# A change to a kernel

A Trainium2 kernel in raw Bass. Each change is traced through the code before it is run; then its result is given, and at the end why.

## The inputs

From the reference program:

~~~python
kernel_name = 'mk_vit_tower_d2_tok_img256_r4_b7e58d'
~~~

The reference program's inputs, by name, type and shape:

~~~text
x: float32 [8, 3, 128, 128]
L0_tok_Wp: float32 [768, 64]
L0_tok_bp: float32 [64]
L0_tok_W1: float32 [2, 64]
L0_tok_b1: float32 [64]
L0_tok_W2: float32 [64, 64]
L0_tok_b2: float32 [64]
L0_attn_gamma: float32 [64]
L0_attn_beta: float32 [64]
L0_attn_Wq: float32 [64, 256]
L0_attn_Wk: float32 [64, 256]
L0_attn_Wv: float32 [64, 256]
L0_attn_Wg: float32 [64, 256]
L0_attn_bg: float32 [256]
L0_attn_Wo: float32 [256, 64]
L0_attn_bo: float32 [64]
L0_ffn_Wr: float32 [64, 64]
L0_ffn_br: float32 [64]
L0_ffn_W1: float32 [64, 64, 128]
L0_ffn_b1: float32 [64, 128]
L0_ffn_W2: float32 [64, 128, 64]
L0_ffn_b2: float32 [64, 64]
L1_attn_W1: float32 [64, 64]
L1_attn_W2: float32 [64, 64]
L1_attn_bias: float32 [64]
L1_attn_memory_weights: float32 [41, 64]
L1_ffn_route_id: int32 [64]
L1_ffn_Wi: float32 [128, 64]
L1_ffn_bi: float32 [128]
L1_ffn_Wr: float32 [2, 16, 128, 128]
L1_ffn_br: float32 [2, 16, 128]
L1_ffn_Ws: float32 [2, 1, 128, 128]
L1_ffn_bs: float32 [2, 1, 128]
L1_ffn_Wo: float32 [64, 128]
L1_ffn_bo: float32 [64]
~~~

## The kernel

This version passes the check below.

~~~python
from contextlib import ExitStack
import concourse.bass as bass
from concourse import mybir
F32 = mybir.dt.float32
F32R = mybir.dt.float32r
BF16 = mybir.dt.bfloat16
I32 = mybir.dt.int32
U32 = mybir.dt.uint32
ALU = mybir.AluOpType
ACT = mybir.ActivationFunctionType
AX = mybir.AxisListType
P = 128
B, CH, IMG, PATCH = 8, 3, 128, 16
NP = IMG // PATCH
T = NP * NP
N = B * T
J = N // P
TJ = T // J
D = 64
HEADS, HC = 8, 32
E, HID = 64, 128
TAPS = 40
PAIRS = TAPS // 2 + 1
NL, NE = 2, 16
EPS = 1e-5
SCALE = 1.0 / (HC ** 0.5) / (T ** 0.5)
KP = CH * PATCH
POS = dict(grid=(3, N), pos_w1=(3, D))
EARLY = dict(ident=(P, P), fold=(P, D), pos_w2=(D + 2, D), gamma=(P, 1), beta=(P, 1),
             bg=(P, HEADS), expert_no=(P, E), off_head=(D, D), part_no=(P, 1), bo_row=(P, D))
LATE = dict(route=(P, T), wr=(D + 1, E), b1_t=(HID, E), b2e=(E, D), w2c=(P, D), mw_t=(P, PAIRS + 1), w1c=(D, D),
            bias_row=(P, D), wi_t=(D, HID), bi=(HID, 1), bs=(HID, NL), ws=(HID, NL * HID), br=(NE, NL * HID),
            wo2_t=(HID, D), bo2_row=(P, D))
KB = CH * PATCH * PATCH // P
PAIR_BANKS = (3, 5, 6, 4, 1, 7)
RING = len(PAIR_BANKS)
FFN_BANKS = (7, 0)
GATE_STEP = 2
TURN_STEP = 2
PEELED = 2
WARM = (0, 0, 0, 0, 0, 0, 0, 0, 0, 0, 0, 0, 0, 0, 0, 0, 0)
def build_tower(nc, I, out):
    with ExitStack() as ctx:
        def sb(name, shape, dt=F32):
            return ctx.enter_context(nc.sbuf_tensor(name, shape, dt))
        def sem(name):
            return ctx.enter_context(nc.semaphore(name))
        bank = [ctx.enter_context(nc.psum_tensor(f"bank{i}", [P, 512], F32)) for i in range(8)]
        gates_dram = nc.dram_tensor("gates_dram", (E, N), F32, kind="Internal")
        pos_table = sb("pos_table", [3, N + D])
        early = sb("early", [P, sum(c for _, c in EARLY.values())])
        late = sb("late", [P, sum(c for _, c in LATE.values())])
        def part(tile, table, name):
            at = 0
            for n, (rows, cols) in table.items():
                if n == name:
                    return tile[0:rows, at:at + cols]
                at += cols
        ident = part(early, EARLY, "ident")
        fold = part(early, EARLY, "fold")
        grid = part(pos_table, POS, "grid")
        pos_w1 = part(pos_table, POS, "pos_w1")
        pos_w2 = part(early, EARLY, "pos_w2")
        gamma = part(early, EARLY, "gamma")
        beta = part(early, EARLY, "beta")
        bg = part(early, EARLY, "bg")
        expert_no = part(early, EARLY, "expert_no")
        off_head = part(early, EARLY, "off_head")
        part_no = part(early, EARLY, "part_no")[0:NE]
        bo_row = part(early, EARLY, "bo_row")
        route = part(late, LATE, "route").bitcast(I32)
        wr = part(late, LATE, "wr")
        b1_t = part(late, LATE, "b1_t")
        b2e = part(late, LATE, "b2e")
        w2c = part(late, LATE, "w2c")
        mw_t = part(late, LATE, "mw_t")
        w1c = part(late, LATE, "w1c")
        bias_row = part(late, LATE, "bias_row")
        wi_t = part(late, LATE, "wi_t")
        bi = part(late, LATE, "bi")
        bs = part(late, LATE, "bs")
        ws = part(late, LATE, "ws")
        br = part(late, LATE, "br").rearrange("e (l o) -> e l o", l=NL)
        wo2_t = part(late, LATE, "wo2_t")
        bo2_row = part(late, LATE, "bo2_row")
        wide = sb("wide", [P, 8 * N])
        patches = wide[:, 0:KB * N].rearrange("p (k n) -> p k n", k=KB)
        wp = sb("wp", [P, KB, D])
        zeros = sb("zeros", [P, N], BF16)
        pos_hid = sb("pos_hid", [D + 2, N])
        room = sb("room", [P, 5 * TJ * D])
        emb_half = room[:, 9 * N:10 * N]
        h0b = sb("h0b", [P, J, D])
        h1 = sb("h1", [P, J, D])
        h2b = sb("h2b", [P, J, D])
        h3b = sb("h3b", [P, J, D])
        h4 = sb("h4", [P, J, D])
        stats = sb("stats", [P, J, 6])
        mean_var = sb("mean_var", [P, J, 2])
        std = sb("std", [P, J])
        rstd = sb("rstd", [P, J])
        eps = sb("eps", [P, 2])
        table_turn = sb("table_turn", [P, 2])
        centred = sb("centred", [P, J, D])
        xn = sb("xn", [P, J, D])
        mn_t = sb("mn_t", [P, 2, P])
        neg_bg = sb("neg_bg", [P, HEADS])
        w_qkvg = sb("w_qkvg", [P, 4, HEADS, D])
        q4 = room[:, 0 * N:2 * N].rearrange("p (l h b) -> p l h b", l=TJ, h=HEADS)
        k4 = room[:, 2 * N:4 * N].rearrange("p (l h b) -> p l h b", l=TJ, h=HEADS)
        v4 = room[:, 4 * N:6 * N].rearrange("p (l h b) -> p l h b", l=TJ, h=HEADS)
        gexp = sb("gexp", [P, HEADS, TJ, B])
        g4 = sb("g4", [P, HEADS, TJ, B])
        vt = room[0:D, 6 * N:10 * N].rearrange("p (l c) -> p l c", l=TJ)
        sm = sb("sm", [D, D])
        sm_max = sb("sm_max", [D, 1])
        sm_bias = sb("sm_bias", [D, 1])
        sm_exp = sb("sm_exp", [D, D])
        sm_sum = sb("sm_sum", [D, 1])
        sm_rec = sb("sm_rec", [D, 1])
        att = sb("att", [D, D])
        att_t = sb("att_t", [D, D])
        o4 = gexp
        wo_diag = sb("wo_diag", [P, HEADS, J * D])
        x2_one = sb("x2_one", [D + 1, N])
        x_ab = sb("x_ab", [P, 2, N], F32R)
        w1_raw = sb("w1_raw", [P, E // 2, HID])
        w1_hl = sb("w1_hl", [P, E, HID], F32R)
        w2e = sb("w2e", [HID, E, D])
        top8 = sb("top8", [P, J, 8])
        top_i = sb("top_i", [P, J, 8], U32)
        top_f = sb("top_f", [P, 2, J])
        gap = sb("gap", [P, J])
        gap_exp = sb("gap_exp", [P, J])
        gate_sum = sb("gate_sum", [P, J])
        gate = sb("gate", [P, 2, J])
        chosen = sb("chosen", [P, 2, J, E])
        comb = sb("comb", [P, J, E])
        gates_sb = room[:, 0:RING * N].rearrange("p (i n) -> p i n", i=RING)
        c_t = room[0:D, 9 * N:10 * N]
        hb = wide[:, 0:4 * N].rearrange("p (u n) -> p u n", u=4)
        prod = wide[:, 4 * N:6 * N].rearrange("p (i n) -> p i n", i=2)
        half = sb("half", [P, N])
        mw_rel = sb("mw_rel", [P, PAIRS])
        wc = sb("wc", [P, PAIRS, D])
        w_total = sb("w_total", [D, D])
        xp = sb("xp", [P, B + N])
        total = sb("total", [D, B])
        route_f = sb("route_f", [P, NP, B])
        route_x = sb("route_x", [P, N])
        mask_t = sb("mask_t", [NE, N])
        wr_t = w1_raw
        ws_t = sb("ws_t", [HID, NL, HID])
        x4_t = room[0:D, 8 * N:9 * N]
        hf = wide[:, 4 * N:7 * N].rearrange("p (l n) -> p l n", l=NL + 1)
        hm = wide[:, 0:4 * N].rearrange("p (u n) -> p u n", u=4)
        dma = {n: sem("dma_" + n) for n in ("pos", "early", "late", "wp", "qkvg", "wo", "w2e", "wr_t", "gates_out", "out")}
        dma_x = [sem(f"dma_x{k}") for k in range(KB // 2)]
        dma_gates = [sem(f"dma_gates{u}") for u in range(RING)]
        dma_w1 = [sem(f"dma_w1_{k}") for k in range(8)]
        zeroed = sem("zeroed")
        pool_step = sem("pool_step")
        dve_step = sem("dve_step")
        act_step = sem("act_step")
        pos_made = sem("pos_made")
        pos_relu = sem("pos_relu")
        emb_made = sem("emb_made")
        emb_kept = sem("emb_kept")
        tok_made = sem("tok_made")
        var_ready = sem("var_ready")
        std_ready = sem("std_ready")
        x_norm = sem("x_norm")
        x1_turned = sem("x1_turned")
        mn_a = sem("mn_a")
        mn_b = sem("mn_b")
        proj_made = sem("proj_made")
        proj_act = sem("proj_act")
        score_made = sem("score_made")
        vt_made = sem("vt_made")
        vt_act = sem("vt_act")
        vt_dve = sem("vt_dve")
        sm_bias_ready = sem("sm_bias_ready")
        sm_exp_ready = sem("sm_exp_ready")
        att_ready = sem("att_ready")
        att_turned = sem("att_turned")
        att_t_ready = sem("att_t_ready")
        o_made = sem("o_made")
        o_gated = sem("o_gated")
        h1_made = sem("h1_made")
        x2_turned = sem("x2_turned")
        x2_kept = sem("x2_kept")
        x_split = sem("x_split")
        x_high = sem("x_high")
        ws_kept = sem("ws_kept")
        logit_made = sem("logit_made")
        table_step = sem("table_step")
        gap_ready = sem("gap_ready")
        gap_exp_ready = sem("gap_exp_ready")
        comb_ready = sem("comb_ready")
        c_turned = sem("c_turned")
        c_kept = sem("c_kept")
        w1_split = sem("w1_split")
        h_made = sem("h_made")
        h_relu = sem("h_relu")
        out_made = sem("out_made")
        prod_ready = sem("prod_ready")
        acc_ready = sem("acc_ready")
        logits_read = sem("logits_read")
        t3_made = sem("t3_made")
        x3_turned = sem("x3_turned")
        xp_top = sem("xp_top")
        xp_low = sem("xp_low")
        total_ready = sem("total_ready")
        wc_ready = sem("wc_ready")
        conv_made = sem("conv_made")
        conv_kept = sem("conv_kept")
        t4_made = sem("t4_made")
        x4_turned = sem("x4_turned")
        x4_kept = sem("x4_kept")
        mask_ready = sem("mask_ready")
        ffn_made = sem("ffn_made")
        ffn_relu = sem("ffn_relu")
        hm_ready = sem("hm_ready")
        hm_used = sem("hm_used")
        t5_made = sem("t5_made")
        h4_ready = sem("h4_ready")
        h_kept = sem("h_kept")
        h1_kept = sem("h1_kept")
        block = ctx.enter_context(nc.Block())
        @block.sync
        def _(sp):
            sp.dma_start(wp[:, :, :], I["wp"]).then_inc(dma["wp"], 16)
            for k in range(KB // 2):
                sp.dma_start(patches[:, 2 * k:2 * k + 2, :], I["patches"][:, 2 * k:2 * k + 2, :]).then_inc(dma_x[k], 16)
            sp.dma_start(early[:, :], I["early"]).then_inc(dma["early"], 16)
            sp.dma_start(w_qkvg[:, :, :, :], I["qkvg"]).then_inc(dma["qkvg"], 16)
            def load_w1(k):
                if k >= 4:
                    sp.wait_ge(w1_split, k - 3)
                for r in range(2):
                    sp.dma_start(w1_raw[r * D:(r + 1) * D, (k % 4) * 8:(k % 4 + 1) * 8, :],
                                 I["w1"][:, 8 * k:8 * k + 8, :]).then_inc(dma_w1[k], 16)
            for k in range(4):
                load_w1(k)
            sp.dma_start(wo_diag[:, :, :], I["wo_diag"]).then_inc(dma["wo"], 16)
            sp.dma_start(late[:, :], I["late"]).then_inc(dma["late"], 16)
            sp.dma_start(w2e[:, :, :], I["w2e"]).then_inc(dma["w2e"], 16)
            for k in range(4, 8):
                load_w1(k)
            def spread(i, u, used):
                if used is not None:
                    sp.wait_ge(prod_ready, used)
                sp.dma_start(gates_sb[:, u, :], gates_dram.ap()[bass.ds(i * 2, 2), :].unsqueeze(1).to_broadcast([2, D, N])).then_inc(dma_gates[u], 16)
            sp.wait_ge(c_kept, 1)
            sp.dma_start(gates_dram.ap(), c_t[:, :]).then_inc(dma["gates_out"], 16)
            sp.wait_ge(dma["gates_out"], 16)
            for i in range(RING):
                spread(i, i, None)
            sp.wait_ge(w1_split, 8)
            sp.dma_start(wr_t[:, :, :], I["wr_t"]).then_inc(dma["wr_t"], 16)
            with sp.Fori(1, E // 2 // RING) as g:
                for u in range(RING):
                    spread(g * RING + u, u, g * RING + (u - RING + 1))
            for i in range(E // 2 // RING * RING, E // 2):
                spread(i, i % RING, i - RING + 1)
            sp.wait_ge(h4_ready, 1)
            sp.dma_start(out, h4[:, :, :]).then_inc(dma["out"], 16)
            sp.wait_ge(dma["out"], 16)
        @block.gpsimd
        def _(pool):
            steps = [0]
            def kept(ins):
                steps[0] += 1
                ins.then_inc(pool_step, 1)
                pool.wait_ge(pool_step, steps[0])
            filled = [0]
            def fill(tile, value):
                filled[0] += 1
                nc.gpsimd.memset(tile, value).then_inc(zeroed, 1)
                pool.wait_ge(zeroed, filled[0])
            fill(zeros[:, :], 0.0)
            fill(pos_hid[D:D + 2, :], 1.0)
            fill(eps[:, 0:1], EPS)
            fill(eps[:, 1:2], EPS * EPS)
            fill(x2_one[D:D + 1, :], 1.0)
            fill(xp[D:P, 0:B], 0.0)
            def split_w1(k):
                es = slice(k * E // 8, (k + 1) * E // 8)
                raw = slice((k % 4) * 8, (k % 4 + 1) * 8)
                pool.wait_ge(dma_w1[k], 32)
                kept(nc.gpsimd.tensor_scalar(w1_hl[:, es, :], w1_raw[:, raw, :], 1.0, 0.0, ALU.mult, ALU.add))
                nc.gpsimd.tensor_tensor(w1_hl[D:P, es, :], w1_raw[D:P, raw, :], w1_hl[D:P, es, :].bitcast(F32),
                                        ALU.subtract).then_inc(w1_split, 1)
                pool.wait_ge(w1_split, k + 1)
            pool.wait_ge(dma["late"], 16)
            kept(nc.gpsimd.tensor_tensor(mw_rel[:, :], mw_t[:, 0:PAIRS], mw_t[:, PAIRS:PAIRS + 1].to_broadcast([P, PAIRS]), ALU.subtract))
            kept(nc.gpsimd.tensor_tensor(wc[:, :, :], mw_rel[:, :].unsqueeze(2).to_broadcast([P, PAIRS, D]),
                                         w2c.unsqueeze(1).to_broadcast([P, PAIRS, D]), ALU.mult))
            kept(nc.gpsimd.tensor_copy(wc[0:D, 0, :], w1c))
            nc.gpsimd.tensor_tensor(w_total[:, :], mw_t[0:D, PAIRS:PAIRS + 1].to_broadcast([D, D]), w2c[0:D],
                                    ALU.mult).then_inc(wc_ready, 1)
            pool.wait_ge(wc_ready, 1)
            for k in range(8):
                split_w1(k)
        @block.scalar
        def _(act):
            A = nc.scalar.activation
            def root(n, scale, which):
                act.wait_ge(var_ready, J * (n + 1))
                A(std[:, :], mean_var[:, :, 1], ACT.Sqrt, bias=eps[:, which:which + 1], scale=scale).then_inc(std_ready, 1)
            def load_table(func, k):
                A(table_turn[:, k:k + 1], eps[:, 0:1], func).then_inc(table_step, 1)
            act.dma_start(pos_table[:, :], I["pos"]).then_inc(dma["pos"], 16)
            act.wait_ge(zeroed, 6)
            load_table(ACT.Sqrt, 0)
            act.wait_ge(pos_made, 1)
            A(pos_hid[0:D, :], bank[3][0:D, :], ACT.Relu).then_inc(pos_relu, 1)
            act.wait_ge(emb_made, 1)
            A(emb_half[:, :], bank[0][:, :], ACT.Copy).then_inc(emb_kept, 1)
            root(0, 1.0 + EPS, 1)
            load_table(ACT.Exp, 1)
            act.wait_ge(x1_turned, 1)
            A(mn_t[:, :, :].rearrange("p q n -> p (q n)"), bank[4][:, 0:2 * P], ACT.Identity, bias=beta, scale=gamma).then_inc(mn_a, 1)
            act.wait_ge(x_norm, 1)
            for h in range(HEADS):
                act.wait_ge(proj_made, 1 + h // 4)
                A(gexp[:, h, :, :].rearrange("p l b -> p (l b)"), bank[6 + h // 4][:, (h % 4) * P:(h % 4 + 1) * P], ACT.Exp,
                  bias=neg_bg[:, h:h + 1], scale=-1.0).then_inc(proj_act, 1)
            for m, dst in enumerate((q4, k4, v4)):
                for r in range(2):
                    act.wait_ge(proj_made, 3 + 2 * m + r)
                    A(dst[:, :, 4 * r:4 * r + 4, :].rearrange("p l h b -> p h l b"),
                      bank[2 * m + r][:, :].rearrange("p (h l b) -> p h l b", h=4, b=B), ACT.Copy).then_inc(proj_act, 1)
            act.wait_ge(sm_bias_ready, 1)
            A(sm_exp[:, :], sm[:, :], ACT.Exp, bias=sm_bias[:, 0:1], scale=SCALE, accum_out=sm_sum[:, 0:1]).then_inc(sm_exp_ready, 1)
            for k in (0, 2):
                act.wait_ge(vt_made, k + 1)
                A(vt[:, 4 * k:4 * k + 4, :].rearrange("p l c -> p (l c)"), bank[1 + k][0:D, :], ACT.Copy).then_inc(vt_act, 1)
            act.wait_ge(table_step, 1)
            load_table(ACT.Sqrt, 0)
            root(1, 1.0, 0)
            act.wait_ge(table_step, 2)
            load_table(ACT.Exp, 1)
            act.wait_ge(x_norm, 2)
            A(h1[:, :, :].rearrange("p j d -> p (j d)"), bank[3][:, 0:J * D], ACT.Copy).then_inc(h1_kept, 1)
            act.wait_ge(x2_turned, 1)
            A(x2_one[0:D, :], bank[4][0:D, :], ACT.Copy).then_inc(x2_kept, 1)
            A(x_ab[0:D, 0, :], bank[4][0:D, :], ACT.Copy).then_inc(x_high, 1)
            act.wait_ge(dma["late"], 16)
            def relu(e, u, pairs_out):
                act.wait_ge(h_made, e + 1)
                if pairs_out is not None:
                    act.wait_ge(out_made, pairs_out)
                A(hb[:, u, :], bank[(0, 2)[u % 2]][:, :], ACT.Relu, bias=b1_t[:, bass.ds(e, 1)]).then_inc(h_relu, 1)
            for e in range(4 * PEELED):
                if e == GATE_STEP:
                    act.wait_ge(gap_ready, 1)
                    A(gap_exp[:, :], gap[:, :], ACT.Exp).then_inc(gap_exp_ready, 1)
                if e == 2 * TURN_STEP + 1:
                    act.wait_ge(c_turned, 1)
                    A(c_t[:, :], bank[1][0:D, :], ACT.Copy).then_inc(c_kept, 1)
                relu(e, e % 4, e // 2 - 1 if e >= 4 else None)
            with act.Fori(PEELED, E // 4) as g:
                for u in range(4):
                    relu(g * 4 + u, u, g * 2 + (u // 2 - 1))
            act.wait_ge(table_step, 3)
            load_table(ACT.Sqrt, 0)
            root(2, 1.0, 0)
            act.wait_ge(x3_turned, 1)
            A(xp[0:D, 0:N], bank[1][0:D, :], ACT.Copy).then_inc(xp_top, 1)
            act.wait_ge(conv_made, 1)
            A(half[:, :], bank[2][:, :], ACT.Copy).then_inc(conv_kept, 1)
            root(3, 1.0, 0)
            act.wait_ge(x4_turned, 1)
            A(x4_t[:, :], bank[5][0:D, :], ACT.Copy).then_inc(x4_kept, 1)
            act.wait_ge(ffn_made, 1)
            A(hf[:, 0, :], bank[6][:, :], ACT.Relu, bias=bi[:, 0:1]).then_inc(ffn_relu, 1)
            for l in range(NL):
                act.wait_ge(hm_used, (l + 1) * NE)
                A(hf[:, l + 1, :], bank[FFN_BANKS[l]][:, :], ACT.Relu, bias=bs[:, l:l + 1]).then_inc(ffn_relu, 1)
        @block.vector
        def _(dve):
            V = nc.vector
            steps = [0]
            def count(ins):
                steps[0] += 1
                ins.then_inc(dve_step, 1)
            def settle():
                dve.wait_ge(dve_step, steps[0])
            def kept(ins):
                count(ins)
                settle()
            def res(b):
                return bank[b][:, 0:J * D].rearrange("p (j d) -> p j d", j=J)
            def keep(n, b, bias, dst):
                V.tensor_tensor(dst[:, :, :], res(b), bias.unsqueeze(1).to_broadcast([P, J, D]), ALU.add).then_inc(h_kept, 1)
            def layer_norm(n, src, dst):
                for j in range(J):
                    count(V.bn_stats(stats[:, j, :], src[:, j, :]))
                settle()
                for j in range(J):
                    V.bn_aggr(mean_var[:, j, :], stats[:, j, :]).then_inc(var_ready, 1)
                dve.wait_ge(var_ready, J * (n + 1))
                kept(V.tensor_tensor(centred[:, :, :], src, mean_var[:, :, 0:1].to_broadcast([P, J, D]), ALU.subtract))
                dve.wait_ge(std_ready, n + 1)
                kept(V.reciprocal(rstd[:, :], std[:, :]))
                V.tensor_tensor(dst, centred[:, :, :], rstd[:, :].unsqueeze(2).to_broadcast([P, J, D]), ALU.mult).then_inc(x_norm, 1)
            dve.wait_ge(dma["early"], 16)
            kept(V.tensor_scalar(neg_bg[:, :], bg, -1.0, None, ALU.mult))
            dve.wait_ge(tok_made, 1)
            layer_norm(0, res(2), xn[:, :, :])
            keep(0, 2, bo_row, h0b)
            dve.wait_ge(proj_act, HEADS)
            kept(V.tensor_scalar(gexp[:, :, :, :], gexp[:, :, :, :], 1.0, None, ALU.add))
            count(V.reciprocal(g4[:, :, :, :], gexp[:, :, :, :]))
            dve.wait_ge(score_made, 1)
            kept(V.tensor_tensor(sm[:, :], bank[0][0:D, 0:D], off_head, ALU.add))
            kept(V.tensor_reduce(sm_max[:, :], sm[:, :], AX.X, ALU.max))
            V.tensor_scalar(sm_bias[:, :], sm_max[:, :], -SCALE, None, ALU.mult).then_inc(sm_bias_ready, 1)
            dve.wait_ge(sm_exp_ready, 1)
            kept(V.reciprocal(sm_rec[:, :], sm_sum[:, :]))
            V.tensor_scalar(att[:, :], sm_exp[:, :], sm_rec[:, 0:1], None, ALU.mult).then_inc(att_ready, 1)
            for k in (1, 3):
                dve.wait_ge(vt_made, k + 1)
                V.tensor_copy(vt[:, 4 * k:4 * k + 4, :].rearrange("p l c -> p (l c)"), bank[1 + k][0:D, :]).then_inc(vt_dve, 1)
            dve.wait_ge(att_turned, 1)
            V.tensor_copy(att_t[:, :], bank[0][0:D, D:2 * D]).then_inc(att_t_ready, 1)
            for k in range(2):
                dve.wait_ge(o_made, k + 1)
                ls = slice(8 * k, 8 * k + 8)
                V.tensor_tensor(o4[:, :, ls, :], bank[(7, 1)[k]][:, :].rearrange("p (l h b) -> p h l b", h=HEADS, b=B),
                                g4[:, :, ls, :], ALU.mult).then_inc(o_gated, 1)
            dve.wait_ge(h1_made, 1)
            dve.wait_ge(x1_turned, 1)
            layer_norm(1, res(3), xn[:, :, :])
            dve.wait_ge(x2_turned, 1)
            kept(V.tensor_copy(x_ab[D:P, 1, :], bank[4][D:P, :]))
            V.tensor_tensor(x_ab[D:P, 0, :], bank[4][D:P, :], x_ab[D:P, 1, :].bitcast(F32), ALU.subtract).then_inc(x_split, 1)
            dve.wait_ge(x2_kept, 1)
            dve.wait_ge(x_high, 1)
            V.tensor_tensor(x_ab[0:D, 1, :], x2_one[0:D, :], x_ab[0:D, 0, :].bitcast(F32), ALU.subtract).then_inc(x_split, 1)
            dve.wait_ge(logit_made, 1)
            for j in range(J):
                count(V.max(top8[:, j, :], bank[7][:, j * E:(j + 1) * E]))
            settle()
            V.tensor_tensor(gap[:, :], top8[:, :, 1], top8[:, :, 0], ALU.subtract).then_inc(gap_ready, 1)
            for j in range(J):
                V.max_index(top_i[:, j, :], top8[:, j, :], bank[7][:, j * E:(j + 1) * E]).then_inc(logits_read, 1)
            dve.wait_ge(logits_read, J)
            kept(V.tensor_copy(top_f[:, :, :].rearrange("p k j -> p j k"), top_i[:, :, 0:2]))
            kept(V.tensor_tensor(chosen[:, :, :, :], top_f[:, :, :].unsqueeze(3).to_broadcast([P, 2, J, E]),
                                 expert_no.unsqueeze(1).unsqueeze(1).to_broadcast([P, 2, J, E]), ALU.is_equal))
            dve.wait_ge(gap_exp_ready, 1)
            kept(V.tensor_scalar(gate_sum[:, :], gap_exp[:, :], 1.0, None, ALU.add))
            kept(V.reciprocal(gate[:, 0, :], gate_sum[:, :]))
            kept(V.tensor_tensor(gate[:, 1, :], gate[:, 0, :], gap_exp[:, :], ALU.mult))
            kept(V.tensor_tensor(chosen[:, :, :, :], chosen[:, :, :, :], gate[:, :, :].unsqueeze(3).to_broadcast([P, 2, J, E]), ALU.mult))
            V.tensor_tensor(comb[:, :, :], chosen[:, 0, :, :], chosen[:, 1, :, :], ALU.add).then_inc(comb_ready, 1)
            def gated(i, u, times, k):
                dve.wait_ge(out_made, i + 1)
                dve.wait_ge(dma_gates[u], times * 16)
                V.tensor_tensor(prod[:, k, :], bank[PAIR_BANKS[u]][:, :], gates_sb[:, u, :], ALU.mult).then_inc(prod_ready, 1)
            def summed(i, k):
                dve.wait_ge(prod_ready, i + 1)
                dve.wait_ge(acc_ready, i)
                V.tensor_tensor(half[:, :], half[:, :], prod[:, k, :], ALU.add).then_inc(acc_ready, 1)
            gated(0, 0, 1, 0)
            dve.wait_ge(prod_ready, 1)
            V.tensor_copy(half[:, :], prod[:, 0, :]).then_inc(acc_ready, 1)
            for i in range(1, RING):
                gated(i, i, 1, i % 2)
                summed(i, i % 2)
            with dve.Fori(1, E // 2 // RING) as g:
                for u in range(RING):
                    gated(g * RING + u, u, g + 1, u % 2)
                    summed(g * RING + u, u % 2)
            for i in range(E // 2 // RING * RING, E // 2):
                gated(i, i % RING, i // RING + 1, i % 2)
                if i < E // 2 - 1:
                    summed(i, i % 2)
            dve.wait_ge(t3_made, 1)
            layer_norm(2, res(0), xn[:, :, :])
            keep(2, 0, bias_row, h2b)
            dve.wait_ge(x3_turned, 1)
            V.tensor_copy(xp[D:P, B:B + N], bank[1][D:P, :]).then_inc(xp_low, 1)
            dve.wait_ge(xp_top, 1)
            V.tensor_reduce(total[:, :], xp[0:D, 0:N].rearrange("p (t b) -> p b t", b=B), AX.X, ALU.add).then_inc(total_ready, 1)
            dve.wait_ge(dma["late"], 16)
            kept(V.tensor_copy(route_f[:, :, :], route.rearrange("p (b y) -> p y b", b=B)))
            kept(V.tensor_copy(route_x[:, :].rearrange("p (y x b) -> p y x b", y=NP, b=B),
                               route_f[:, :, :].unsqueeze(2).to_broadcast([P, NP, NP, B])))
            V.tensor_scalar(mask_t[:, :], route_x[0:NE, :], part_no, None, ALU.is_equal).then_inc(mask_ready, 1)
            V.tensor_tensor(ws_t[:, :, :], ws.rearrange("p (l o) -> p l o", l=NL), ident.unsqueeze(1).to_broadcast([P, NL, P]),
                            ALU.add).then_inc(ws_kept, 1)
            dve.wait_ge(t4_made, 1)
            layer_norm(3, res(3), xn[:, :, :])
            keep(3, 3, bo2_row, h3b)
            for l in range(NL):
                dve.wait_ge(ffn_relu, l + 1)
                for e in range(NE):
                    n = l * NE + e
                    if n >= 4:
                        dve.wait_ge(hm_used, n - 3)
                    V.scalar_tensor_tensor(hm[:, n % 4, :], route_x[:, :], float(e), hf[:, l, :], ALU.is_equal, ALU.mult).then_inc(hm_ready, 1)
            dve.wait_ge(t5_made, 1)
            V.tensor_copy(h4[:, :, :], res(1)).then_inc(h4_ready, 1)
        @block.tensor
        def _(pe):
            mm = nc.tensor.matmul
            def keep_warm(n, b=5):
                for _ in range(n):
                    mm(bank[b][:, :], zeros[:, 0:P], zeros[:, :], start=True, stop=True)
            def turn_twice(dst, made):
                for j in range(J):
                    for r in range(2):
                        last = mm(bank[dst][r * D:(r + 1) * D, j * P:(j + 1) * P], xn[:, j, :], ident, start=True, stop=True)
                last.then_inc(made, 1)
            pe.wait_ge(zeroed, 1)
            keep_warm(WARM[0])
            pe.wait_ge(dma["wp"], 16)
            for k in range(KB):
                if k == 2:
                    pe.wait_ge(dma["pos"], 16)
                    mm(bank[3][0:D, :], pos_w1, grid, start=True, stop=True).then_inc(pos_made, 1)
                if k % 2 == 0:
                    pe.wait_ge(dma_x[k // 2], 16)
                r = k % 2
                last = mm(bank[0][r * D:(r + 1) * D, :], wp[:, k, :], patches[:, k, :], start=(k < 2), stop=(k >= KB - 2))
            last.then_inc(emb_made, 1)
            pe.wait_ge(dma["early"], 16)
            pe.wait_ge(pos_relu, 1)
            pe.wait_ge(zeroed, 2)
            keep_warm(WARM[1])
            pe.wait_ge(emb_kept, 1)
            for j in range(J):
                dst = bank[2][:, j * D:(j + 1) * D]
                mm(dst, pos_hid[:, j * P:(j + 1) * P], pos_w2, start=True, stop=False)
                last = mm(dst, emb_half[:, j * P:(j + 1) * P], fold, start=False, stop=True)
            last.then_inc(tok_made, 1)
            keep_warm(WARM[2])
            pe.wait_ge(x_norm, 1)
            for q in range(2):
                last = nc.tensor.transpose(bank[4][:, q * P:(q + 1) * P], xn[:, 2 * q:2 * q + 2, :].rearrange("p r d -> p (r d)"), ident)
            last.then_inc(x1_turned, 1)
            keep_warm(WARM[3])
            pe.wait_ge(dma["qkvg"], 16)
            pe.wait_ge(mn_a, 1)
            for n, m in enumerate((3, 0, 1, 2)):
                if n == 2:
                    pe.wait_ge(h_kept, 1)
                for h in range(HEADS):
                    for q in range(2):
                        last = mm(bank[2 * m + h // 4][q * D:(q + 1) * D, (h % 4) * P:(h % 4 + 1) * P],
                                  w_qkvg[:, m, h, :], mn_t[:, q, :], start=True, stop=True)
                    if h % 4 == 3:
                        last.then_inc(proj_made, 1)
            pe.wait_ge(proj_act, HEADS + 4)
            for l in range(TJ):
                last = mm(bank[0][0:D, 0:D], q4[:, l, :, :].rearrange("p h b -> p (h b)"),
                          k4[:, l, :, :].rearrange("p h b -> p (h b)"), start=(l == 0), stop=(l == TJ - 1))
            last.then_inc(score_made, 1)
            pe.wait_ge(proj_act, HEADS + 6)
            for l in range(TJ):
                last = nc.tensor.transpose(bank[1 + l // 4][0:D, (l % 4) * P:(l % 4 + 1) * P],
                                           v4[:, l, :, :].rearrange("p h b -> p (h b)"), ident)
                if l % 4 == 3:
                    last.then_inc(vt_made, 1)
            keep_warm(WARM[4])
            pe.wait_ge(att_ready, 1)
            nc.tensor.transpose(bank[0][0:D, D:2 * D], att[:, :], ident[0:D, 0:D]).then_inc(att_turned, 1)
            keep_warm(WARM[5])
            pe.wait_ge(att_t_ready, 1)
            pe.wait_ge(vt_act, 2)
            pe.wait_ge(vt_dve, 2)
            for l in range(TJ):
                last = mm(bank[(7, 1)[l // 8]][:, (l % 8) * D:(l % 8 + 1) * D], vt[:, l, :], att_t[:, :], start=True, stop=True)
                if l % 8 == 7:
                    last.then_inc(o_made, 1)
            def open_with(dst, kept_h):
                mm(bank[dst][:, 0:J * D], ident, kept_h[:, :, :].rearrange("p j d -> p (j d)"), start=True, stop=False)
            open_with(3, h0b)
            pe.wait_ge(dma["wo"], 16)
            keep_warm(WARM[6])
            pe.wait_ge(o_gated, 2)
            for h in range(HEADS):
                last = mm(bank[3][:, 0:J * D], o4[:, h, :, :].rearrange("p l b -> p (l b)"), wo_diag[:, h, :],
                          start=False, stop=(h == HEADS - 1))
            last.then_inc(h1_made, 1)
            keep_warm(WARM[7])
            pe.wait_ge(x_norm, 2)
            turn_twice(4, x2_turned)
            pe.wait_ge(dma["late"], 16)
            keep_warm(WARM[8])
            pe.wait_ge(x2_kept, 1)
            for j in range(J):
                last = mm(bank[7][:, j * E:(j + 1) * E], x2_one[:, j * P:(j + 1) * P], wr, start=True, stop=True)
            last.then_inc(logit_made, 1)
            keep_warm(WARM[9])
            pe.wait_ge(h1_kept, 1)
            pe.wait_ge(x_high, 1)
            pe.wait_ge(x_split, 1)
            def first_layer(e):
                if e % 8 == 0:
                    pe.wait_ge(w1_split, e // 8 + 1)
                if e >= 2:
                    pe.wait_ge(h_relu, e - 1)
                mm(bank[(0, 2)[e % 2]][:, :], w1_hl[:, e, :], x_ab[:, 0, :], start=True, stop=False)
                if e == 0:
                    pe.wait_ge(x_split, 2)
                mm(bank[(0, 2)[e % 2]][:, :], w1_hl[:, e, :], x_ab[:, 1, :], start=False, stop=True).then_inc(h_made, 1)
            def second_layer(i):
                pe.wait_ge(h_relu, 2 * i + 2)
                if i >= RING:
                    pe.wait_ge(prod_ready, i - RING + 1)
                for k in range(2):
                    e = 2 * i + k
                    last = mm(bank[PAIR_BANKS[i % RING]][k * D:(k + 1) * D, :], w2e[:, e, :], hb[:, e % 4, :], start=True, stop=True)
                last.then_inc(out_made, 1)
            pe.wait_ge(dma["w2e"], 16)
            for i in range(E // 2):
                first_layer(2 * i)
                if i == TURN_STEP:
                    pe.wait_ge(comb_ready, 1)
                    for j in range(J):
                        last = nc.tensor.transpose(bank[1][0:D, j * P:(j + 1) * P], comb[:, j, :], ident)
                    last.then_inc(c_turned, 1)
                first_layer(2 * i + 1)
                if i == TURN_STEP + 1:
                    pe.wait_ge(c_kept, 1)
                    pe.wait_ge(logits_read, J)
                if i >= 1:
                    second_layer(i - 1)
            second_layer(E // 2 - 1)
            pe.wait_ge(h_relu, E)
            open_with(0, h1)
            for j in range(J):
                mm(bank[0][:, j * D:(j + 1) * D], c_t[:, j * P:(j + 1) * P], b2e, start=False, stop=False)
            def fold_rows(dst, src, last_part, made=None):
                for j in range(J):
                    last = mm(bank[dst][:, j * D:(j + 1) * D], src[:, j * P:(j + 1) * P], fold, start=False, stop=last_part and j == J - 1)
                if last_part:
                    last.then_inc(made, 1)
            keep_warm(WARM[10], 2)
            pe.wait_ge(acc_ready, E // 2 - 1)
            fold_rows(0, half, False)
            pe.wait_ge(prod_ready, E // 2)
            fold_rows(0, prod[:, 1, :], True, t3_made)
            keep_warm(WARM[11])
            pe.wait_ge(x_norm, 3)
            turn_twice(1, x3_turned)
            keep_warm(WARM[12])
            pe.wait_ge(wc_ready, 1)
            pe.wait_ge(xp_top, 1)
            pe.wait_ge(xp_low, 1)
            for i in range(PAIRS):
                r, lag = i % 2, 2 * i * B
                k = P if i < PAIRS - 1 else D
                if i == 1:
                    pe.wait_ge(total_ready, 1)
                    mm(bank[2][D:P, :].rearrange("p (t b) -> p t b", b=B), w_total[:, :],
                       total[:, :].unsqueeze(1).to_broadcast([D, T, B]), start=True, stop=False)
                last = mm(bank[2][r * D:(r + 1) * D, lag:N], wc[0:k, i, :], xp[0:k, 0:N - lag], start=(i == 0), stop=(i >= PAIRS - 2))
            last.then_inc(conv_made, 1)
            pe.wait_ge(h_kept, 2)
            open_with(3, h2b)
            keep_warm(WARM[13])
            pe.wait_ge(conv_kept, 1)
            fold_rows(3, half, True, t4_made)
            pe.wait_ge(mask_ready, 1)
            for l in range(NL):
                mm(bank[FFN_BANKS[l]][:, :], br[:, l, :], mask_t[:, :], start=True, stop=False)
            keep_warm(WARM[14], 2)
            pe.wait_ge(x_norm, 4)
            for j in range(J):
                last = nc.tensor.transpose(bank[5][0:D, j * P:(j + 1) * P], xn[:, j, :], ident)
            last.then_inc(x4_turned, 1)
            keep_warm(WARM[15], 2)
            pe.wait_ge(x4_kept, 1)
            mm(bank[6][:, :], wi_t, x4_t[:, :], start=True, stop=True).then_inc(ffn_made, 1)
            pe.wait_ge(dma["wr_t"], 16)
            pe.wait_ge(ws_kept, 1)
            for l in range(NL):
                acc = bank[FFN_BANKS[l]][:, :]
                keep_warm(WARM[16], 2)
                pe.wait_ge(ffn_relu, l + 1)
                mm(acc, ws_t[:, l, :], hf[:, l, :], start=False, stop=False)
                for e in range(NE):
                    n = l * NE + e
                    pe.wait_ge(hm_ready, n + 1)
                    last = mm(acc, wr_t[:, n, :], hm[:, n % 4, :], start=False, stop=(e == NE - 1))
                    last.then_inc(hm_used, 1)
            pe.wait_ge(h_kept, 3)
            open_with(1, h3b)
            pe.wait_ge(ffn_relu, NL + 1)
            for j in range(J):
                last = mm(bank[1][:, j * D:(j + 1) * D], hf[:, NL, j * P:(j + 1) * P], wo2_t, start=False, stop=(j == J - 1))
            last.then_inc(t5_made, 1)
def table(names, rows, height=P):
    import numpy as np
    wide = np.zeros((height, sum(c for _, c in names.values())), np.float32)
    at = 0
    for name, (r, c) in names.items():
        wide[0:r, at:at + c] = rows[name]
        at += c
    return wide
def laid_out(x, w):
    import numpy as np
    def twice(a):
        return np.concatenate([a, a])
    def every_row(a, r=P):
        return np.broadcast_to(a.reshape(1, -1), (r, a.size))
    head = np.arange(D) // B
    t = np.arange(N) // B
    last = np.float32(NP - 1)
    c = dict(ident=np.eye(P, dtype=np.float32), fold=twice(np.eye(D, dtype=np.float32)),
             expert_no=every_row(np.arange(E, dtype=np.float32)), part_no=np.arange(P, dtype=np.float32)[:, None],
             off_head=np.where(head[:, None] == head[None, :], 0.0, -1e30).astype(np.float32),
             grid=np.stack([(t // NP).astype(np.float32) / last, (t % NP).astype(np.float32) / last, np.ones(N, np.float32)]))
    c["pos_w1"] = np.concatenate([w["L0_tok_W1"], w["L0_tok_b1"][None]])
    c["pos_w2"] = np.concatenate([w["L0_tok_W2"], w["L0_tok_b2"][None], w["L0_tok_bp"][None]])
    c["gamma"] = twice(w["L0_attn_gamma"])[:, None]
    c["beta"] = twice(w["L0_attn_beta"])[:, None]
    c["bg"] = np.concatenate([w["L0_attn_bg"].reshape(HEADS, HC).T] * J)
    c["bo_row"] = every_row(w["L0_attn_bo"])
    c["route"] = every_row(w["L1_ffn_route_id"]).view(np.float32)
    c["wr"] = np.concatenate([w["L0_ffn_Wr"], w["L0_ffn_br"][None]])
    c["b1_t"] = w["L0_ffn_b1"].T
    c["b2e"] = w["L0_ffn_b2"]
    c["w2c"] = twice(w["L1_attn_W2"])
    mw = w["L1_attn_memory_weights"]
    taps = np.zeros((PAIRS + 1, 2, D), np.float32)
    taps[0:PAIRS - 1] = mw[0:TAPS].reshape(PAIRS - 1, 2, D)
    taps[PAIRS - 1, 0] = mw[TAPS]
    taps[PAIRS, :] = mw[0]
    c["mw_t"] = taps.reshape(PAIRS + 1, P).T
    c["w1c"] = w["L1_attn_W1"]
    c["bias_row"] = every_row(w["L1_attn_bias"])
    c["wi_t"] = w["L1_ffn_Wi"].T
    c["bi"] = w["L1_ffn_bi"][:, None]
    c["bs"] = w["L1_ffn_bs"][:, 0].T
    c["ws"] = w["L1_ffn_Ws"][:, 0].transpose(2, 0, 1).reshape(HID, NL * HID)
    c["br"] = w["L1_ffn_br"].transpose(1, 0, 2).reshape(NE, NL * HID)
    c["wo2_t"] = w["L1_ffn_Wo"].T
    c["bo2_row"] = every_row(w["L1_ffn_bo"])
    qkvg = np.zeros((2, D, 4, HEADS, 2, HC), np.float32)
    for m, n in enumerate("qkvg"):
        for r in range(2):
            qkvg[r, :, m, :, r, :] = w["L0_attn_W" + n].reshape(D, HEADS, HC)
    wo = np.zeros((J, HC, HEADS, J, D), np.float32)
    for j in range(J):
        wo[j, :, :, j, :] = w["L0_attn_Wo"].reshape(HEADS, HC, D).transpose(1, 0, 2)
    patches = x.reshape(B, CH, NP, PATCH, NP, PATCH).transpose(1, 3, 5, 2, 4, 0).reshape(KB, P, N)
    return dict(
        pos=table(POS, c, 3), early=table(EARLY, c), late=table(LATE, c),
        patches=patches.transpose(1, 0, 2), wp=w["L0_tok_Wp"].reshape(KB, P, D).transpose(1, 0, 2),
        qkvg=qkvg.reshape(P, 4, HEADS, D), wo_diag=wo.reshape(P, HEADS, J * D),
        w1=w["L0_ffn_W1"].transpose(1, 0, 2), w2e=w["L0_ffn_W2"].transpose(1, 0, 2),
        wr_t=w["L1_ffn_Wr"].transpose(3, 0, 1, 2).reshape(HID, NL * NE, HID))
def kernel(**inputs):
    import numpy as _np
    import concourse.bacc as _bacc
    from concourse import mybir as _mybir
    from concourse.bass_utils import run_bass_kernel_spmd as _run
    nc = _bacc.Bacc("TRN2", target_bir_lowering=False, num_devices=1)
    arrays, aps = {}, {}
    inputs = {name: _np.asarray(a) for name, a in inputs.items()}
    for name, a in laid_out(inputs.pop("x"), inputs).items():
        a = _np.ascontiguousarray(a)
        arrays[f"in_{name}"] = a
        aps[name] = nc.dram_tensor(f"in_{name}", a.shape, _mybir.dt.from_np(a.dtype), kind="ExternalInput").ap()
    out = nc.dram_tensor("out", (P, J, D), F32, kind="ExternalOutput").ap()
    build_tower(nc, aps, out)
    r = _run(nc, [arrays], core_ids=[0])
    return r.results[0]["out"].reshape(TJ, B, J, D).transpose(1, 2, 0, 3).reshape(B, T, D)
~~~

## The check

Each version is built for the chip and then run in the instruction-level simulator with its race detector on. The run must end, and the outputs must be finite and agree with the reference within bounds. A version can fail by a data race, a semaphore race, a deadlock, NaN or inf, wrong values, a read of memory that it has not written, or a refusal by the build. The simulator fills memory that was never written with NaN and refuses most reads of bytes that still belong to an earlier tile.

## Change 1, to the kernel above

~~~diff
--- before.py
+++ after.py
@@ -34,6 +34,7 @@
 KB = CH * PATCH * PATCH // P
 PAIR_BANKS = (3, 5, 6, 4, 1, 7)
 RING = len(PAIR_BANKS)
+PE_PAIRS = 9
 FFN_BANKS = (7, 0)
 GATE_STEP = 2
 TURN_STEP = 2
@@ -142,7 +143,8 @@
         prod = wide[:, 4 * N:6 * N].rearrange("p (i n) -> p i n", i=2)
         half = sb("half", [P, N])
         mw_rel = sb("mw_rel", [P, PAIRS])
-        wc = sb("wc", [P, PAIRS, D])
+        wc = sb("wc", [P, PE_PAIRS, D])
+        x_taps = prod
         w_total = sb("w_total", [D, D])
         xp = sb("xp", [P, B + N])
         total = sb("total", [D, B])
@@ -212,6 +214,7 @@
         xp_low = sem("xp_low")
         total_ready = sem("total_ready")
         wc_ready = sem("wc_ready")
+        taps_ready = sem("taps_ready")
         conv_made = sem("conv_made")
         conv_kept = sem("conv_kept")
         t4_made = sem("t4_made")
@@ -294,8 +297,8 @@
                 pool.wait_ge(w1_split, k + 1)
             pool.wait_ge(dma["late"], 16)
             kept(nc.gpsimd.tensor_tensor(mw_rel[:, :], mw_t[:, 0:PAIRS], mw_t[:, PAIRS:PAIRS + 1].to_broadcast([P, PAIRS]), ALU.subtract))
-            kept(nc.gpsimd.tensor_tensor(wc[:, :, :], mw_rel[:, :].unsqueeze(2).to_broadcast([P, PAIRS, D]),
-                                         w2c.unsqueeze(1).to_broadcast([P, PAIRS, D]), ALU.mult))
+            kept(nc.gpsimd.tensor_tensor(wc[:, :, :], mw_rel[:, 0:PE_PAIRS].unsqueeze(2).to_broadcast([P, PE_PAIRS, D]),
+                                         w2c.unsqueeze(1).to_broadcast([P, PE_PAIRS, D]), ALU.mult))
             kept(nc.gpsimd.tensor_copy(wc[0:D, 0, :], w1c))
             nc.gpsimd.tensor_tensor(w_total[:, :], mw_t[0:D, PAIRS:PAIRS + 1].to_broadcast([D, D]), w2c[0:D],
                                     ALU.mult).then_inc(wc_ready, 1)
@@ -456,6 +459,13 @@
             kept(V.tensor_tensor(gate[:, 1, :], gate[:, 0, :], gap_exp[:, :], ALU.mult))
             kept(V.tensor_tensor(chosen[:, :, :, :], chosen[:, :, :, :], gate[:, :, :].unsqueeze(3).to_broadcast([P, 2, J, E]), ALU.mult))
             V.tensor_tensor(comb[:, :, :], chosen[:, 0, :, :], chosen[:, 1, :, :], ALU.add).then_inc(comb_ready, 1)
+            dve.wait_ge(dma["late"], 16)
+            kept(V.tensor_copy(route_f[:, :, :], route.rearrange("p (b y) -> p y b", b=B)))
+            kept(V.tensor_copy(route_x[:, :].rearrange("p (y x b) -> p y x b", y=NP, b=B),
+                               route_f[:, :, :].unsqueeze(2).to_broadcast([P, NP, NP, B])))
+            V.tensor_scalar(mask_t[:, :], route_x[0:NE, :], part_no, None, ALU.is_equal).then_inc(mask_ready, 1)
+            V.tensor_tensor(ws_t[:, :, :], ws.rearrange("p (l o) -> p l o", l=NL), ident.unsqueeze(1).to_broadcast([P, NL, P]),
+                            ALU.add).then_inc(ws_kept, 1)
             def gated(i, u, times, k):
                 dve.wait_ge(out_made, i + 1)
                 dve.wait_ge(dma_gates[u], times * 16)
@@ -485,13 +495,16 @@
             V.tensor_copy(xp[D:P, B:B + N], bank[1][D:P, :]).then_inc(xp_low, 1)
             dve.wait_ge(xp_top, 1)
             V.tensor_reduce(total[:, :], xp[0:D, 0:N].rearrange("p (t b) -> p b t", b=B), AX.X, ALU.add).then_inc(total_ready, 1)
-            dve.wait_ge(dma["late"], 16)
-            kept(V.tensor_copy(route_f[:, :, :], route.rearrange("p (b y) -> p y b", b=B)))
-            kept(V.tensor_copy(route_x[:, :].rearrange("p (y x b) -> p y x b", y=NP, b=B),
-                               route_f[:, :, :].unsqueeze(2).to_broadcast([P, NP, NP, B])))
-            V.tensor_scalar(mask_t[:, :], route_x[0:NE, :], part_no, None, ALU.is_equal).then_inc(mask_ready, 1)
-            V.tensor_tensor(ws_t[:, :, :], ws.rearrange("p (l o) -> p l o", l=NL), ident.unsqueeze(1).to_broadcast([P, NL, P]),
-                            ALU.add).then_inc(ws_kept, 1)
+            dve.wait_ge(wc_ready, 1)
+            for i in range(PE_PAIRS, PAIRS):
+                rows, lag, r = P if i < PAIRS - 1 else D, 2 * i * B, i % 2
+                sums = x_taps[0:rows, r, lag:N]
+                if i < PE_PAIRS + 2:
+                    V.tensor_scalar(sums, xp[0:rows, 0:N - lag], mw_rel[0:rows, i:i + 1], None, ALU.mult).then_inc(taps_ready, 1)
+                else:
+                    dve.wait_ge(taps_ready, i - PE_PAIRS - 1)
+                    V.scalar_tensor_tensor(sums, xp[0:rows, 0:N - lag], mw_rel[0:rows, i:i + 1], sums, ALU.mult,
+                                           ALU.add).then_inc(taps_ready, 1)
             dve.wait_ge(t4_made, 1)
             layer_norm(3, res(3), xn[:, :, :])
             keep(3, 3, bo2_row, h3b)
@@ -652,14 +665,17 @@
             pe.wait_ge(wc_ready, 1)
             pe.wait_ge(xp_top, 1)
             pe.wait_ge(xp_low, 1)
-            for i in range(PAIRS):
+            for i in range(PE_PAIRS):
                 r, lag = i % 2, 2 * i * B
-                k = P if i < PAIRS - 1 else D
                 if i == 1:
                     pe.wait_ge(total_ready, 1)
                     mm(bank[2][D:P, :].rearrange("p (t b) -> p t b", b=B), w_total[:, :],
                        total[:, :].unsqueeze(1).to_broadcast([D, T, B]), start=True, stop=False)
-                last = mm(bank[2][r * D:(r + 1) * D, lag:N], wc[0:k, i, :], xp[0:k, 0:N - lag], start=(i == 0), stop=(i >= PAIRS - 2))
+                mm(bank[2][r * D:(r + 1) * D, lag:N], wc[:, i, :], xp[:, 0:N - lag], start=(i == 0), stop=False)
+            pe.wait_ge(taps_ready, PAIRS - PE_PAIRS)
+            for i in (PE_PAIRS, PE_PAIRS + 1):
+                r, lag = i % 2, 2 * i * B
+                last = mm(bank[2][r * D:(r + 1) * D, lag:N], w2c, x_taps[:, r, lag:N], start=False, stop=True)
             last.then_inc(conv_made, 1)
             pe.wait_ge(h_kept, 2)
             open_with(3, h2b)
~~~

### Trace

1. The hunks in order.
   - `PE_PAIRS = 9` is added.
   - `wc` shrinks to [P, 9, D], and `x_taps = prod` names wide columns 4N:6N.
   - Semaphore `taps_ready` is added.
   - Pool builds `wc` from `mw_rel[:, 0:PE_PAIRS]`.
   - The route_f, route_x, mask_t and ws_t block moves on the Vector queue from after `total` to just after `comb`.
   - In its old place stand `dve.wait_ge(wc_ready, 1)` and a loop over i = 9..20 that reads `xp` and `mw_rel` and writes `x_taps`.
   - The PE conv loop runs 9 pairs. It then waits for `taps_ready` and runs two matmuls with `w2c` and `x_taps` into bank 2.

2. Arithmetic. TAPS = 40, so PAIRS = 21 and the Vector loop makes 12 trips.
   - The old term for pair i was `wc[:, i, :]`, that is mw_rel[p,i]·w2c[p,:], contracted with `xp[:, 0:N-lag]`.
   - The new form sums mw_rel[p,i]·xp over i of one parity and contracts the sum once with `w2c`, which is algebraically the same.
   - i = 9: r = 1, lag 144. i = 10: r = 0, lag 160. Later lags of each parity are larger, so the first trip of each parity initialises every column that later trips or the PE touch (144:512 and 160:512).
   - i = 20: rows = 64, r = 0, lag 320. It leaves rows 64..127 alone, as the old k = D did.
   - `wc[0:D, 0, :]` is still replaced by w1c, inside the kept range. The values agree.

3. Is the accumulation chain ordered? The wait is `taps_ready, i - PE_PAIRS - 1`.
   - i = 11 waits for 1, the increment of i = 9, which shares r = 1.
   - i = 12 waits for 2, from i = 10. i = 15 waits for 5, from i = 13.
   - i = 20 waits for 10, from i = 18. The total is 12.
   - PE waits for PAIRS - PE_PAIRS = 12, so it sees both finished sums. All increments come from the one Vector queue, which is strict FIFO, so no foreign increment can satisfy a wait.

4. Does writing `x_taps` hit live data in `prod`?
   - PE reads `prod[:, 1, :]` in the fold that raises `t3_made`. Vector waited on `t3_made` before layer_norm(2).
   - `prod[:, 0, :]` was last read by summed(30). Its `acc_ready` 31 is awaited by PE before the folds, and so before `t3_made`.
   - `hf` also covers 4N:7N. ACT first writes it after `ffn_made`, which PE raises after the tap matmuls, and matmuls complete in program order. The overlap is safe.

5. Moved block: its wait on `dma["late"]` moves with it, and the late load does not depend on comb.
   - route_f, route_x, mask_t and ws_t are separate buffers. The two copies are `kept`, so mask_t reads finished data.
   - `ident` arrived with `early`, awaited at the head of the Vector stream. No cycle appears: `late` is queued before any `w1_split` wait on sync.
   - The last-loop readers of `route_x` come far later, as before.

6. `mw_rel` is written by Pool under `kept`, before `wc_ready`. Vector now waits `wc_ready`, 1, so the scalar column is complete. `w2c` is in late, for which PE waited before the router. Its [P, D] shape gives K = 128, M = 64, which fits the output half-bank.

7. Who writes the `xp` bytes that the new loop reads? The first trip reads `xp[0:128, 0:368]`.
   - Rows 0..63 come from ACT, `xp[0:D, 0:N]`, increment `xp_top`. Vector waits for `xp_top`, 1.
   - Rows 64..127, columns 0..7 come from Pool's `fill(xp[D:P, 0:B], 0.0)`, the sixth fill. ACT waited `zeroed`, 6 at its start, so `xp_top` covers it.
   - Rows 64..127, columns 8..519 come from Vector itself: `V.tensor_copy(xp[D:P, B:B + N], bank[1][D:P, :]).then_inc(xp_low, 1)`.
   The question is whether Vector waits for that copy to complete before i = 9.

8. The Vector instructions after the copy are `dve.wait_ge(xp_top, 1)`, the reduce of `xp[0:D, 0:N]` into `total`, `dve.wait_ge(wc_ready, 1)`, then the tensor_scalar of i = 9.
   - `xp_top` is raised by ACT after `x3_turned` and is independent of the Vector copy.
   - `wc_ready` is raised by Pool early on and says nothing about it.
   - The reduce increments `total_ready`, for which only PE waits.
   - `xp_low` is waited for only by PE: `pe.wait_ge(xp_low, 1)`.
   No semaphore edge leads from the copy's completion to the new read.

9. Does queue order close this? The Trainium skill's page on VectorE perf modes states that the DRAIN does not make a same-engine read after write safe, and that a semaphore is wanted. It also says that one intervening op removed the stale read when measured. The reduce is such an op, so silicon might give right values, but that is a measurement of staleness and not a completion edge. In the old code the reduce touched only ACT's rows, so no Vector instruction read the copied rows and the missing wait did no harm.

10. Does the rest of the Vector stream rely on bare queue order for read after write? bn_stats is followed by `settle()`, bn_aggr by `var_ready`, prod by `prod_ready`, half by `acc_ready`, and the router chain by `kept`. Each read of a Vector result follows a wait that covers its writer. The new read of `xp` rows 64..127 stands alone without one, at columns 8..367 for i = 9. It recurs at i = 10. From i = 11 the wait on `taps_ready` orders later instructions after i = 9, though not the first reads.

11. Remaining places.
   - Bank 2: start=True at i = 0 for rows 0..63 and at w_total for rows 64..127. The rest accumulate, and each half ends with one stop=True. ACT reads after `conv_made`.
   - Operands are fp32 in SBUF with [P, 1] pointer scalars, and `sums` is used in place element by element with identical patterns. Starts are all partition 0, so no cross-quadrant pair arises.
   - Space falls through the smaller `wc`.

12. Weighing: values, counts, buffer reuse and legality all hold. The one fault is the unordered write and read of `xp[D:P, 8:368]` on Vector, present on every schedule. A race detector that requires completion edges inside one engine's pipeline should report it at the tensor_scalar of i = 9. The forecast is a data race; the residual doubt is whether the intervening reduce satisfies the detector.

Verdict before the run: it fails with a data race (chance of passing: 8 in 100).

### Result

The version failed with a data race.

~~~text
RaceCondition: Single-core race (core 0)
READ(xp) without proper synchronization with prior op WRITE(xp) which is DVE instruction #135, but this READ is only synchronized with DVE instructions through #133.
Prior Instruction I-628 : DVE TensorCopy wait:S[x3_turned]>=1 out=[dt.float32@xp_set+33288:[[520, 64], [1, 512]]] in=[dt.float32@bank1_set+32768:[[512, 64], [1, 512]]]  update:S[xp_low]++1
Current Instruction I-632 : DVE TensorScalarPtr wait:S[wc_ready]>=1 out=[dt.float32@wide_set+2704:[[4096, 128], [1, 368]]] in=[dt.float32@xp_set:[[520, 128], [1, 368]], dt.float32@mw_rel_set+9:[[21, 128], [1, 1]]] op0=AluOpType.mult reverse0=False op1=AluOpType.bypass reverse1=False apply_transpose=False is_tensor_scalar_addr=False is_scalar_tensor_tensor=False is_tensor_tensor_scan=False negate_second_output=False  update:S[taps_ready]++1
~~~

## Trying a fix

Steps 7 to 10 found it: the unsynchronised WRITE(xp), DVE instruction #135, is the TensorCopy I-628 raising `xp_low`, and I-632 is the tensor_scalar of i = 9, ordered only through #133. A `xp_low` wait before the loop orders i = 9 and 10 alike.

~~~diff
--- before.py
+++ after.py
@@ -497,4 +497,5 @@
             V.tensor_reduce(total[:, :], xp[0:D, 0:N].rearrange("p (t b) -> p b t", b=B), AX.X, ALU.add).then_inc(total_ready, 1)
             dve.wait_ge(wc_ready, 1)
+            dve.wait_ge(xp_low, 1)
             for i in range(PE_PAIRS, PAIRS):
                 rows, lag, r = P if i < PAIRS - 1 else D, 2 * i * B, i % 2
~~~

The copy's own increment now precedes every tap read of `xp` rows 64..127, on all twelve trips. `xp_low` reaches 1 from that copy alone, earlier in the same queue, so no deadlock arises, and PE's wait on it is unaffected. The remaining risk is a fault hidden behind the first: reuse of `prod` as `x_taps`, the pair chains, or `hf` over the same bytes. The trace's waits cover those, though rounding of the new sums is untested. Chance of passing: 88 in 100.

The patched version passed the check.

The run confirms that one Vector-side wait closes the race and that the check finds no second fault behind it; the patched version was not run on a chip. The wait stands before all twelve trips, but only eleven of them read `xp` rows 64..127: i = 20 reads rows 0..63 alone. The patch cures the fault: the missing completion edge now exists before the tap loop. It keeps the whole change and gives up only the freedom to start i = 9 before the copy has completed, with the reduce already between them. The outputs also stayed within bounds, so the rounding of the new sums passed.

## Why change 1 failed

The rule, from the message: a read of bytes that the same engine wrote needs a wait that covers the writer, or an explicit drain between the two, and queue order with another instruction between is not enough. Before the change no such wait was needed, since Vector read only `xp[0:D, 0:N]`, ACT's rows, and PE, which read the copied rows, waited for `xp_low`.

On a chip, likely no harm. The Trainium skill's page on VectorE perf modes measured that one intervening op removes the stale read, and the reduce intervenes. Its model of held instructions also has the reduce start only after the copy finishes, since their SBUF outputs start in quadrants 0 and 2. Not run on a chip.

The trace in hindsight. The forecast of a data race was right, and by the real cause. Step 8 decided it, with the overlap that step 7 supplied.

The result settles the doubt in step 12: the intervening reduce does not satisfy the detector.

The trace named no second fault, and the patched version showed none.

To carry over. When a Vector instruction newly reads a buffer filled in parts by several engines, find a Vector-side wait that covers each part, directly or through a chain of waits, including the part Vector wrote itself whose semaphore only another engine awaited.
